# A change to a kernel

A Trainium2 kernel in raw Bass. Each change is traced through the code before it is run; then its result is given, and at the end why.

## The inputs

The reference program's inputs, by name, type and shape:

~~~text
x: float32 [4, 512, 512]
ctx_1024: float32 [4, 512, 256]
L0_xattn_in_proj_w: float32 [512, 256]
L0_xattn_conv_w: float32 [512, 4]
L0_xattn_conv_b: float32 [512]
L0_xattn_x_proj_w: float32 [48, 512]
L0_xattn_dt_proj_w: float32 [512, 16]
L0_xattn_dt_proj_b: float32 [512]
L0_xattn_A_log: float32 [512, 16]
L0_xattn_D: float32 [512]
L0_ffn_wa: float32 [512, 16]
L0_ffn_rg: float32 [16, 512, 256]
L0_ffn_rgb: float32 [16, 256]
L0_ffn_rw1: float32 [16, 512, 256]
L0_ffn_rb1: float32 [16, 256]
L0_ffn_rw2: float32 [16, 256, 512]
L0_ffn_rb2: float32 [16, 512]
L0_ffn_sg: float32 [2, 512, 256]
L0_ffn_sgb: float32 [2, 256]
L0_ffn_sw1: float32 [2, 512, 256]
L0_ffn_sb1: float32 [2, 256]
L0_ffn_sw2: float32 [2, 256, 512]
L0_ffn_sb2: float32 [2, 512]
~~~

## The kernel

This version passes the check below. Parts that the changes do not touch are left out, as marked.

~~~python
from contextlib import ExitStack
import concourse.bass as bass
from concourse import mybir
F32 = mybir.dt.float32
I32 = mybir.dt.int32
U32 = mybir.dt.uint32
ALU = mybir.AluOpType
ACT = mybir.ActivationFunctionType
AX_X = mybir.AxisListType.X
P = 128
BANK = 512
B, L, D = 4, 512, 512
DM, DI, DS, DR, DC = 256, 512, 16, 16, 4
E, SH, F, TOPK = 16, 2, 256, 2
T = B * L
NT = T // P
LT = L // P
EC = DI // P
KC = D // P
MC = DM // P
FC = F // P
STEPS = B * DS
NBLK = (T * TOPK + E * (P - 1)) // P
SLOTS = 3
RING = 4
XD = DR + 2 * DS
EPS = 1e-5
def kernel_body(nc, x, ctx_t, in_proj_t, conv_w, conv_b, x_proj_t, dt_proj_t, dt_b,
# ... lines 29 to 32 left out
    with ExitStack() as ctx:
        def sb(name, shape, dt=F32):
            return ctx.enter_context(nc.sbuf_tensor(name, shape, dt))
        def sem(name):
            return ctx.enter_context(nc.semaphore(name))
        ps = ctx.enter_context(nc.psum_tensor("ps", [P, 8, BANK], F32))
        r0 = sb("r0", [P, 10240])
        ru = sb("ru", [P, EC * T])
        rd = sb("rd", [P, EC * T])
        rt = sb("rt", [P, NT * DI])
        acc = sb("acc", [P, NT, DI])
        def view(region, start, *shape):
            n = 1
            for s in shape:
                n *= s
            v = region[:, start:start + n]
            if len(shape) == 2:
                v = v.rearrange("p (a b) -> p a b", b=shape[1])
            if len(shape) == 3:
                v = v.rearrange("p (a b c) -> p a b c", b=shape[1], c=shape[2])
            return v
# ... lines 54 to 56 left out
        delta = view(rd, 0, EC, T)
# ... lines 58 to 66 left out
        decay = view(r0, 0, 2, EC, L)
        state = view(r0, 4096, 2, EC, L)
        dbu_t = view(ru, 0, 2, LT, DI)
        MAC = LT - 1
        xb = (view(r0, 8192, LT, D), view(r0, 0, LT, D))
        xn = (view(r0, 6144, LT, D), view(r0, 2048, LT, D))
        gate = view(r0, 4096, EC, L)
        SIDE_BANK = (4, 5, 6, 7)
        xn_t = view(rd, 0, KC, T)
# ... lines 76 to 88 stand in the diff
        down_w = view(r0, SLOTS * KC * 2 * F, SLOTS, FC * D).rearrange("p s (c d) -> p s c d", c=FC)
        ident = sb("ident", [P, P])
        before = sb("before", [P, P])
# ... lines 92 to 98 left out
        nega = sb("nega", [P, EC, DS])
        bc = sb("bc", [P, NT, XD])
        bcol = sb("bcol", [P, 2, LT])
        wa_sb = sb("wa_sb", [P, KC, E])
# ... lines 103 to 109 stand in the diff
        shift = sb("shift", [P, 4])
        var_eps = sb("var_eps", [P, 4])
        stats2 = sb("stats2", [P, 4, 6])
# ... lines 113 to 124 left out
        pair = sb("pair", [P, TOPK, NT, 2])
        pad_i = sb("pad_i", [NBLK, P], I32)
        iota_i = sb("iota_i", [P, 48], I32)
        iota_f = sb("iota_f", [P, 48])
        tok_i = sb("tok_i", [P, NT], I32)
# ... lines 130 to 137 stand in the diff
        slot_base = sb("slot_base", [P, E])
        place = sb("place", [P, NT, E])
        picked = sb("picked", [P, TOPK, NT, E])
        slot_f = sb("slot_f", [P, TOPK, NT])
        slot = sb("slot", [P, TOPK, NT], U32)
        blk_cmp = sb("blk_cmp", [P, NBLK, E])
        blk_f = sb("blk_f", [P, NBLK])
        blk_e = sb("blk_e", [P, NBLK], I32)
        blk_new = sb("blk_new", [P, NBLK])
        blk_run = sb("blk_run", [P, NBLK])
        blk_load = sb("blk_load", [P, NBLK], I32)
        blk_slot = sb("blk_slot", [P, NBLK], I32)
        pair_r = sb("pair_r", [NBLK, P, 2])
# ... lines 151 to 174 stand in the diff
            return tensor[:, bass.ds(t, 1)].rearrange("p o n -> p (o n)")
        def since(eng, semaphore, count):
            if not (isinstance(count, int) and count <= 0):
                eng.wait_ge(semaphore, count)
        def wait_apart(eng, semaphore, count):
            eng.wait_ge(semaphore, count)
            eng.sem_inc(S["waits_passed"], 1)
        block = ctx.enter_context(nc.Block())
        ds = bass.ds
        @block.sync
        def _(sp):
            s = S
            sp.dma_start(inp_sb, in_proj_t).then_inc(s["loaded_first"], 16)
            sp.dma_start(convw_sb[:], conv_w).then_inc(s["loaded_first"], 16)
            sp.dma_start(convb_sb[:], conv_b).then_inc(s["loaded_first"], 16)
            for b in range(B):
                sp.dma_start(ctx_sb[:, :, b * L:(b + 1) * L], ctx_t[:, :, b * L:(b + 1) * L]).then_inc(s[f"ctx_{b}"], 16)
            sp.dma_start(xproj_sb[:], x_proj_t).then_inc(s["loaded_scan"], 16)
            sp.dma_start(dtproj_sb[:], dt_proj_t).then_inc(s["loaded_scan"], 16)
            sp.dma_start(dtb_sb[:], dt_b).then_inc(s["loaded_scan"], 16)
            sp.dma_start(dskip_sb[:], d_skip).then_inc(s["loaded_scan"], 16)
            sp.dma_start(nega[:], a_log).then_inc(s["loaded_scan"], 16)
            sp.dma_start(wa_sb[:], wa).then_inc(s["loaded_shared"], 16)
# ... lines 198 to 204 stand in the diff
            sp.dma_start(sup_sb, s_up).then_inc(s["loaded_shared"], 16)
            sp.wait_ge(s["mac_done"], MAC * STEPS)
            sp.dma_start(xb[1], x[1]).then_inc(s["x_odd"], 16)
            sp.dma_start(sdown_sb, s_down).then_inc(s["loaded_sdown"], 16)
            sp.dma_start(b1_all, r_b1.unsqueeze(0).to_broadcast([P, E, 2 * F])).then_inc(s["loaded_bias"], 16)
            for b in range(B):
# ... lines 211 to 223 left out
            def load(weights, r_weights, loaded, j, r):
# ... lines 225 to 227 left out
                sp.dma_start(weights[:, ds(slot_j, 1)], r_weights[ds(e, 1)], cond=new).then_inc(s[f"{loaded}_{r}"], 16)
# ... lines 229 to 232 left out
            def load_down(j, r):
                if not isinstance(j, int) or j >= SLOTS:
                    wait_apart(sp, s["o_ready"], j - SLOTS + 1)
                load(down_w, r_down, "down", j, r)
            load_up(0, 0)
            load_up(1, 1)
            load_up(2, 2)
            load_down(0, 0)
# ... lines 241 to 246 stand in the diff
            with sp.Fori(1, (NBLK - 2) // RING) as jj:
                for r in range(RING):
                    load_up(RING * jj + r + 2, (r + 2) % RING)
                    load_down(RING * jj + r, r)
            for j in range((NBLK - 2) // RING * RING, NBLK):
# ... lines 252 to 255 left out
        def _(pool):
            s = S
            pool.memset(ident[:], 0.0).then_inc(s["consts_zeroed"], 1)
# ... lines 259 to 261 left out
            pool.iota(pad_i[:], [[1, P]], base=T, channel_multiplier=0).then_inc(s["consts_zeroed"], 1)
# ... lines 263 to 272 left out
            pool.dma_start(xn_dram[T:T + P, :], no_rows).then_inc(s["pad_stored"], 16)
            pool.dma_start(out[T:T + P, :], no_rows).then_inc(s["pad_stored"], 16)
            pool.dma_start(pair_dram.rearrange("(j p) o -> j (p o)", p=P),
                           pair_r[:].rearrange("j p o -> j (p o)")).then_inc(s["id_zero"], 16)
            pool.tensor_copy(iota_f[:], iota_i[:]).then_inc(s["consts_made"], 1)
            pool.tensor_copy(tok_f[:], tok_i[:]).then_inc(s["consts_made"], 1)
            pool.wait_ge(s["loaded_scan"], 16 * 5)
            for ec in range(EC):
                pool.tensor_scalar(diag_d[:, ec], ident[:], dskip_sb[:, ec:ec + 1], 1.0, ALU.mult,
                                   ALU.mult).then_inc(s["diag_made"], 1)
            def less_lost(b):
# ... lines 284 to 286 left out
                pool.tensor_tensor(d, d, e_abs[:, b % 2], ALU.subtract).then_inc(s["relu_less"], 1)
            def delta_u(b):
                pool.wait_ge(s["delta_ready"], b + 1)
                pool.wait_ge(s["xd_ready"], b + 1)
                pool.wait_ge(s["dsk_ready"], LT * (b + 1))
                ub = u[:, :, b * L:(b + 1) * L]
                pool.tensor_tensor(ub, delta[:, :, b * L:(b + 1) * L], ub, ALU.mult).then_inc(s["du_made"], 1)
            less_lost(0)
            less_lost(1)
            delta_u(0)
            delta_u(1)
            def rstd_first(b):
                pool.wait_ge(s["ln1_var"], b + 1)
# ... lines 300 to 307 stand in the diff
            def turned_products(b, n, half):
                k = b * DS + n
                since(pool, s["dbu_ready"], EC * (k - 1))
                pool.tensor_copy(bcol[:, half], bc[:, b * LT:(b + 1) * LT, ds(n + DR, 1)].rearrange(
                    "p t o -> p (t o)")).then_inc(s["bcol_ready"], 1)
                wait_apart(pool, s["bcol_ready"], k + 1)
                for lt in range(LT):
                    pool.tensor_scalar(dbu_t[:, half, lt], du_t[:, b * LT + lt], bcol[:, half, lt:lt + 1],
                                       1.0, ALU.mult, ALU.mult).then_inc(s["dbut_ready"], 1)
            def add_product(b, n, half):
                k = b * DS + n
                wait_apart(pool, s["prod_made"], k + 1)
                since(pool, s["prod_added"], k)
                pool.tensor_tensor(acc[:, b * LT + MAC], acc[:, b * LT + MAC], prod[:, half], ALU.add).then_inc(s["prod_added"], 1)
            LAG = 3
            for b in range(B):
                for n in range(4):
                    turned_products(b, n, n % 2)
                    k = b * DS + n - LAG
                    if k >= 0:
                        add_product(k // DS, k % DS, k % 2)
                with pool.Fori(2, DS // 2) as nn:
                    for half in range(2):
                        turned_products(b, 2 * nn + half, half)
# ... lines 332 to 338 stand in the diff
                pool.wait_ge(s["ln2_var"], b + 1)
                pool.tensor_tensor(rstd2[:], var_eps2[:], minus_half[:], ALU.pow).then_inc(s["ln2_rstd"], 1)
            def base(b):
                for lt in range(LT):
                    t = b * LT + lt
                    pool.wait_ge(s["xn_ready"], t + 1)
                    pool.tensor_tensor(acc[:, t], acc[:, t], xn[b % 2][:, lt], ALU.add).then_inc(s["base_xn"], 1)
                    pool.wait_ge(s["base_xn"], t + 1)
                    pool.tensor_tensor(acc[:, t], acc[:, t], sb2_sb[:, 0], ALU.add).then_inc(s["base_ready"], 1)
# ... lines 348 to 355 left out
            pool.wait_ge(s["weights_ready"], TOPK)
            pool.wait_ge(s["id_zero"], 16)
            for k in range(TOPK):
                for t in range(NT):
                    pool.indirect_dma_start(out=pair_dram, out_offset=bass.IndirectOffsetOnAxis(slot[:, k, t:t + 1], 0),
                                            in_=pair[:, k, t, :], in_offset=None).then_inc(s["ids_stored"], 16)
# ... lines 362 to 365 left out
            pool.wait_ge(s["sh_ready"], SH * FC * B)
            def fetch(j):
                pool.indirect_dma_start(out=xg[:, j % RING], out_offset=None, in_=xn_dram,
                                        in_offset=bass.IndirectOffsetOnAxis(ids[:, j:j + 1], 0)).then_inc(
                                            s[f"xg_{j % RING}"], 16)
# ... lines 371 to 380 stand in the diff
            for j in range(NBLK):
                if j + RING < NBLK:
                    pool.wait_ge(s["xgt_ready"], j + 1)
                    fetch(j + RING)
                pool.wait_ge(s["y_ready"], j + 1)
                if j > 0:
                    pool.wait_ge(s["y_even" if j % 2 else "y_odd"], 16 * ((j + 1) // 2))
                pool.indirect_dma_start(out=out, out_offset=bass.IndirectOffsetOnAxis(ids[:, j:j + 1], 0),
                                        in_=y_sb[:, j % 2], in_offset=None, compute_op=ALU.add).then_inc(
                                            s["y_odd" if j % 2 else "y_even"], 16)
            pool.wait_ge(s["y_even"], 16 * ((NBLK + 1) // 2))
            pool.wait_ge(s["y_odd"], 16 * (NBLK // 2))
        @block.scalar
        def _(act):
            s = S
            act.wait_ge(s["loaded_scan"], 16 * 5)
            act.activation(nega[:], nega[:], ACT.Exp).then_inc(s["alog_exp"], 1)
            act.wait_ge(s["alog_exp"], 1)
            act.mul(nega[:], nega[:], -1.0).then_inc(s["nega_made"], 1)
            act.wait_ge(s["loaded_first"], 16 * 3)
            act.preload_act_table(ACT.Silu)
            def last_tap(i):
                act.wait_ge(s["proj_ready"], i + 1)
                since(act, s["u_ready"], i - 3)
                act.activation(conv[:, i % 4], ps[:, PROJ_BANK[i % 4]], ACT.Identity, bias=convb_sb[:, i % EC:i % EC + 1],
                               scale=convw_sb[:, i % EC, DC - 1:DC]).then_inc(s["conv_first"], 1)
# ... lines 407 to 438 left out
            def exponential(b):
# ... lines 440 to 446 left out
                act.activation(e_abs[:, b % 2], e_abs[:, b % 2], ACT.Exp, scale=-1.0).then_inc(s["exp_made"], 1)
            def logarithm(b):
                act.wait_ge(s["lost_made"], b + 1)
                act.activation(one_e[:, b % 2], one_e[:, b % 2], ACT.Ln).then_inc(s["ln_made"], 1)
            def copy_du(b):
                for lt in range(0, LT, 2):
                    t = b * LT + lt
                    act.wait_ge(s["dut_ready"], t + 1)
                    act.copy(du_t[:, t], ps[:, TURN_BANK[lt]]).then_inc(s["dut_copied_a"], 1)
# ... lines 456 to 469 left out
            copy_du(3)
            act.wait_ge(s["nega_made"], 1)
            act.wait_ge(s["delta_ready"], B)
# ... lines 473 to 479 stand in the diff
                since(act, s["prod_added"], k - 1)
                act.wait_ge(s["st_ready"], LT * (k + 1))
                act.activation(prod[:, half], ps[:, 4 + MAC], ACT.Copy,
                               scale=tile(bc, t)[:, ds(k % DS + DR + DS, 1)]).then_inc(s["prod_made"], 1)
# ... lines 484 to 493 left out
            def gates(b):
                act.wait_ge(s["ln1_ready"], b + 1)
                since(act, s["gt_ready"], LT * b)
                for ec in range(EC):
                    act.activation(gate[:, ec], xb[b % 2][:, ec], ACT.Silu, bias=shift[:, ec:ec + 1],
                                   scale=rstd[:, ec:ec + 1]).then_inc(s["gate_ready"], 1)
# ... lines 500 to 505 left out
            def gelu(i):
                q = i % (SH * FC)
                act.wait_ge(s["sh_ready"], i + 1)
                since(act, s["sy_ready"], i - 1)
                act.activation(sg[:, i % 2], ps[:, 2 * (i % 2)], ACT.Gelu,
                               bias=sbg_sb[:, q // FC, q % FC:q % FC + 1]).then_inc(s["sg_ready"], 1)
            def copy_logits(first, last):
# ... lines 513 to 527 stand in the diff
            gelu(0)
            gelu(1)
            turn_normed(1)
            gates(2)
            gelu(2)
            gelu(3)
            turn_normed(2)
            gates(3)
            copy_logits(0, B - 1)
            gelu(4)
            gelu(5)
            turn_normed(3)
            gelu(6)
# ... lines 541 to 555 stand in the diff
                act.copy(xg_t[:, half], ps[:, 4]).then_inc(s["xgt_copied"], 1)
            def hidden_gate(j, half):
                act.wait_ge(s["hb_ready"], j + 1)
                act.activation(hg[:, half], hb[:, half, 0:F], ACT.Gelu).then_inc(s["hg_ready"], 1)
            def turn_hidden(j, half):
# ... lines 561 to 570 stand in the diff
            turn_hidden(0, 0)
            turn_tokens(2, 0)
# ... lines 573 to 598 stand in the diff
            for i in range(NT):
                dve.wait_ge(s["conv_first"], i + 1)
                c, ec = conv[:, i % 4], i % EC
                for back in range(1, DC):
                    if back > 1:
                        dve.wait_ge(s["conv_tap"], (DC - 2) * i + back - 1)
                    dve.scalar_tensor_tensor(
                        out=c[:, back:L], in0=ps[:, PROJ_BANK[i % 4], 0:L - back],
                        scalar=convw_sb[:, ec, DC - 1 - back:DC - back], in1=c[:, back:L],
                        op0=ALU.mult, op1=ALU.add).then_inc(s["conv_done" if back == DC - 1 else "conv_tap"], 1)
            def one_and_lost(b):
# ... lines 610 to 612 left out
                dve.tensor_scalar(one_b, e_b, 1.0, None, ALU.add).then_inc(s["onep_made"], 1)
# ... lines 614 to 616 left out
            def less_lost(b):
# ... lines 618 to 620 left out
                dve.tensor_tensor(d, d, e_abs[:, b % 2], ALU.subtract).then_inc(s["relu_less_v"], 1)
            def add_logarithm(b):
                d = delta[:, :, b * L:(b + 1) * L]
                dve.wait_ge(s["ln_made"], b + 1)
                if b < 2:
                    dve.wait_ge(s["relu_less"], b + 1)
                else:
                    dve.wait_ge(s["relu_less_v"], b - 1)
                dve.tensor_tensor(d, one_e[:, b % 2], d, ALU.add).then_inc(s["delta_ready"], 1)
            def first_norm(b):
                dve.wait_ge(s["x_odd" if b % 2 else "x_even"], 16 * (b // 2 + 1))
                for ec in range(EC):
                    dve.bn_stats(stats[:, ec], xb[b % 2][:, ec]).then_inc(s["ln1_stat"], 1)
                dve.wait_ge(s["ln1_stat"], EC * (b + 1))
                for ec in range(EC):
                    dve.bn_aggr(meanvar[:, ec], stats[:, ec]).then_inc(s["ln1_aggr"], 1)
                dve.wait_ge(s["ln1_aggr"], EC * (b + 1))
                since(dve, s["gate_ready"], EC * b)
                dve.tensor_scalar(var_eps[:], meanvar[:, :, 1], EPS, None, ALU.add).then_inc(s["ln1_var"], 1)
                dve.wait_ge(s["ln1_rstd"], b + 1)
                dve.scalar_tensor_tensor(out=shift[:], in0=meanvar[:, :, 0], scalar=-1.0, in1=rstd[:],
                                         op0=ALU.mult, op1=ALU.mult).then_inc(s["ln1_ready"], 1)
            def copy_du(b):
                for lt in range(1, LT, 2):
                    t = b * LT + lt
                    dve.wait_ge(s["dut_ready"], t + 1)
                    dve.tensor_copy(du_t[:, t], ps[:, TURN_BANK[lt]]).then_inc(s["dut_copied_v"], 1)
            one_and_lost(0)
            one_and_lost(1)
            add_logarithm(0)
# ... lines 651 to 662 stand in the diff
            dve.wait_ge(s["bc_copied"], B)
# ... lines 664 to 674 stand in the diff
                    t = (k // DS) * LT + lt
                    dve.wait_ge(s["st_ready"], LT * k + lt + 1)
# ... lines 677 to 682 stand in the diff
            with dve.Fori(1, STEPS // 2) as kk:
                for half in range(2):
# ... lines 685 to 687 left out
            def gate_and_add(b, tiles):
                for lt in tiles:
                    t = b * LT + lt
                    dve.wait_ge(s["gt_ready"], t + 1)
                    dve.tensor_tensor(acc[:, t], ps[:, SIDE_BANK[lt]], acc[:, t], ALU.mult).then_inc(s["gated"], 1)
                    dve.wait_ge(s["gated"], t + 1)
                    dve.tensor_tensor(acc[:, t], acc[:, t], xb[b % 2][:, lt], ALU.add).then_inc(s["x1_ready"], 1)
                    dve.wait_ge(s["x1_ready"], t + 1)
                    dve.bn_stats(stats2[:, lt], acc[:, t]).then_inc(s["ln2_stat"], 1)
                    dve.wait_ge(s["ln2_stat"], t + 1)
                    dve.bn_aggr(meanvar2[:, lt], stats2[:, lt]).then_inc(s["ln2_aggr"], 1)
            def normed(b):
                dve.wait_ge(s["ln2_aggr"], LT * (b + 1))
                dve.tensor_scalar(var_eps2[:], meanvar2[:, :, 1], EPS, None, ALU.add).then_inc(s["ln2_var"], 1)
# ... lines 702 to 706 left out
                for lt in range(LT):
                    dve.tensor_scalar(xn[b % 2][:, lt], acc[:, b * LT + lt], meanvar2[:, lt, 0:1], rstd2[:, lt:lt + 1],
                                      ALU.subtract, ALU.mult).then_inc(s["xn_ready"], 1)
            def hidden_shared(i):
                q = i % (SH * FC)
                dve.wait_ge(s["sg_ready"], i + 1)
                since(dve, s["so_ready"], LT * (i // (SH * FC)))
                dve.scalar_tensor_tensor(out=sy_t[:, q], in0=ps[:, 2 * (i % 2) + 1],
                                         scalar=sb1_sb[:, q // FC, q % FC:q % FC + 1], in1=sg[:, i % 2],
                                         op0=ALU.add, op1=ALU.mult).then_inc(s["sy_ready"], 1)
            def add_shared(b):
                for lt in range(LT):
                    t = b * LT + lt
# ... lines 720 to 730 stand in the diff
                for t in range(NT):
                    dve.max(top[:, t], aff[:, t]).then_inc(s["top_made"], 1)
# ... lines 733 to 736 left out
                dve.tensor_copy(topf[:], topi[:, :, 0:TOPK]).then_inc(s["topf_made"], 1)
# ... lines 738 to 742 left out
                dve.wait_ge(s["hot_made"], TOPK)
                dve.tensor_tensor(member[:], hot[:, 0], hot[:, 1], ALU.add).then_inc(s["member_made"], 1)
            def weigh_pairs():
                dve.tensor_tensor(wsum[:], top[:, :, 0], top[:, :, 1], ALU.add).then_inc(s["wsum_made"], 1)
                dve.wait_ge(s["wsum_made"], 1)
                dve.reciprocal(wsum[:], wsum[:]).then_inc(s["wrec_made"], 1)
                dve.wait_ge(s["wrec_made"], 1)
# ... lines 750 to 761 stand in the diff
                dve.wait_ge(s["cnt_made"], 1)
                dve.tensor_tensor(full[:], cnt_blk[:].unsqueeze(2).to_broadcast([P, E, E]),
                                  iota_f[:, 0:E].unsqueeze(1).to_broadcast([P, E, E]), ALU.is_gt).then_inc(s["full_made"], 1)
                dve.wait_ge(s["full_made"], 1)
                dve.tensor_reduce(nblk[:], full[:], AX_X, ALU.add).then_inc(s["nblk_made"], 1)
                dve.wait_ge(s["nblk_made"], 1)
                dve.tensor_tensor_scan(blk_end[:], ones[:, 0:E], nblk[:], 0.0, ALU.mult, ALU.add).then_inc(s["end_made"], 1)
# ... lines 769 to 772 left out
                dve.scalar_tensor_tensor(out=place[:], in0=slot_base[:].unsqueeze(1).to_broadcast([P, NT, E]),
                                         scalar=float(P), in1=ps[:, SIDE_BANK[1], 0:NT * E].rearrange("p (t e) -> p t e", e=E),
                                         op0=ALU.mult, op1=ALU.add).then_inc(s["place_made"], 1)
                dve.wait_ge(s["place_made"], 1)
                for k in range(TOPK):
                    dve.tensor_tensor(picked[:, k], hot[:, k], place[:], ALU.mult).then_inc(s["picked_made"], 1)
                dve.wait_ge(s["picked_made"], TOPK)
                dve.tensor_reduce(slot_f[:], picked[:], AX_X, ALU.add).then_inc(s["slotf_made"], 1)
                dve.wait_ge(s["slotf_made"], 1)
                dve.tensor_copy(slot[:], slot_f[:]).then_inc(s["slots_ready"], 1)
                dve.tensor_tensor(blk_cmp[:], blk_end[:].unsqueeze(1).to_broadcast([P, NBLK, E]),
                                  iota_f[:, 0:NBLK].unsqueeze(2).to_broadcast([P, NBLK, E]), ALU.is_le).then_inc(s["blkc_made"], 1)
                dve.wait_ge(s["blkc_made"], 1)
                dve.tensor_reduce(blk_f[:], blk_cmp[:], AX_X, ALU.add).then_inc(s["blkf_made"], 1)
                dve.wait_ge(s["blkf_made"], 1)
                dve.tensor_scalar(blk_e[:], blk_f[:], float(E - 1), None, ALU.min).then_inc(s["blkm_made"], 1)
# ... lines 789 to 835 left out
            hidden_shared(10)
            hidden_shared(11)
# ... lines 838 to 848 stand in the diff
            add_shared(3)
            dve.wait_ge(s["blocks_ready"], 2)
            dve.wait_ge(s["loaded_bias"], 16)
            def hidden(j, half):
                e = dve.value_load(blk_e[0:1, ds(j, 1)], min_val=0, max_val=E - 1)
                dve.wait_ge(s["h_ready"], j + 1)
                dve.tensor_tensor(hb[:, half], ps[:, half], tile(b1_all, e), ALU.add).then_inc(s["hb_ready"], 1)
                since(dve, s["hyt_ready"], j - 1)
# ... lines 857 to 868 stand in the diff
            def project_in(b):
                pe.wait_ge(s[f"ctx_{b}"], 16)
                for ec in range(EC):
                    i = b * EC + ec
                    since(pe, s["conv_done"], i - 3)
# ... lines 874 to 877 left out
            def project_x(b):
# ... lines 879 to 884 left out
                for lt in range(LT):
# ... lines 886 to 890 left out
                    mm.then_inc(s["dsk_ready"], 1)
                    if lt == 1:
                        pe.wait_ge(s["xd_copied"], b + 1)
                        since(pe, s["bc_copied"], b)
                        for i in range(LT):
                            mm = pe.transpose(ps[:, 3, i * XD:(i + 1) * XD], x_dbl[0:XD, b, i * P:(i + 1) * P], ident[0:XD, 0:XD])
                        mm.then_inc(s["bc_ready"], 1)
            def project_dt(b):
                pe.wait_ge(s["xd_copied"], b + 1)
                for ec in range(EC):
                    since(pe, s["dt_read"], EC * (b - 1) + ec + 1)
# ... lines 902 to 908 stand in the diff
                for lt in range(LT):
                    t = b * LT + lt
                    since(pe, s["dut_copied_v" if lt % 2 else "dut_copied_a"], 2 * (b - 1) + lt // 2 + 1)
                    for ec in range(EC):
                        mm = pe.transpose(ps[:, TURN_BANK[lt], ec * P:(ec + 1) * P], u[:, ec, t * P:(t + 1) * P], ident[:])
                    mm.then_inc(s["dut_ready"], 1)
            pe.wait_ge(s["loaded_first"], 16 * 3)
            project_in(0)
            pe.wait_ge(s["loaded_scan"], 16 * 5)
# ... lines 918 to 932 left out
            pe.wait_ge(s["dut_copied_a"], NT // 2)
            pe.wait_ge(s["dut_copied_v"], NT // 2)
# ... lines 935 to 959 left out
            def turn_gates(b):
                pe.wait_ge(s["gate_ready"], EC * (b + 1))
                since(pe, s["xnt_copied"], LT * b)
                if b == B - 1:
                    pe.wait_ge(s["logits_copied"], 1)
                    pe.wait_ge(s["so_added"], LT)
# ... lines 966 to 982 left out
            def up_shared(i):
                b, q = i // (SH * FC), i % (SH * FC)
                e, fc = q // FC, q % FC
                pe.wait_ge(s["xnt_copied"], LT * (b + 1))
                since(pe, s["sy_ready"], i - 1)
                for part in range(2):
                    col = part * F + fc * P
                    for kc in range(KC):
# ... lines 991 to 998 stand in the diff
                    pe.wait_ge(s["loaded_sdown"], 16)
                    pe.wait_ge(s["xnt_copied"], LT * (B - 1))
                if b == 1:
                    pe.wait_ge(s["xnt_copied"], LT * B)
# ... lines 1003 to 1030 stand in the diff
                    mm = pe.matmul(ps[:, SIDE_BANK[0], 0:E], ones[:], member[:, t], start=(t == 0), stop=(t == NT - 1))
                mm.then_inc(s["count_ready"], 1)
                pe.matmul(ps[:, SIDE_BANK[1], 0:NT * E], before[:], member[:].rearrange("p t e -> p (t e)"), start=True, stop=False)
                for t in range(NT - 1):
# ... lines 1035 to 1041 stand in the diff
            turn_normed(0)
            up_shared(0)
            turn_gates(1)
            up_shared(1)
# ... lines 1046 to 1059 left out
            up_shared(7)
            down_shared(1)
            up_shared(8)
            up_shared(9)
            count_and_rank()
# ... lines 1065 to 1082 stand in the diff
            mm.then_inc(s["idst_ready"], 1)
            down_shared(3)
            pe.wait_ge(s["blocks_ready"], 2)
            pe.wait_ge(s["sy_ready"], SH * FC * B)
            pe.wait_ge(s["ids_ready"], 2)
            pe.wait_ge(s["so_added"], NT)
# ... lines 1089 to 1104 left out
            def turn_hidden(j, r):
                pe.wait_ge(s["hy_ready"], j + 1)
                since(pe, s["hyt_copied"], j - 1)
                for fc in range(FC):
                    mm = pe.transpose(ps[:, 2 + r % 2, fc * P:(fc + 1) * P], hy[:, r % 2, fc * P:(fc + 1) * P], ident[:])
                mm.then_inc(s["hyt_ready"], 1)
            def down(j, r, round_):
# ... lines 1112 to 1118 stand in the diff
                                   start=(fc == 0), stop=(fc == FC - 1))
                mm.then_inc(s["o_ready"], 1)
            def step(j, round_, r):
                up(j + 1, (r + 1) % RING, round_ + (r + 1) // RING)
# ... lines 1123 to 1187 left out
~~~

## The check

Each version is built for the chip and then run in the instruction-level simulator with its race detector on. The run must end, and the outputs must be finite and agree with the reference within bounds. A version can fail by a data race, a semaphore race, a deadlock, NaN or inf, wrong values, a read of memory that it has not written, or a refusal by the build. The simulator fills memory that was never written with NaN and refuses most reads of bytes that still belong to an earlier tile. The race detector takes semaphore waits and drains, with what follows from them, as order. Queue order serves between TensorE's matmuls and transposes, except in the row-tile case below; on another engine it does not order a compute instruction's write after an earlier compute instruction's read, whatever the distance. It also counts as data races, when nothing orders them, two engines on one PSUM bank and 32-partition quadrant, reads included; two matmuls from different row tiles of one tiling mode into one bank and quadrant; and two Pool instructions in which different Q7 cores both read or both write the same 16 partitions, the cores being counted from each operand's start partition. A wait on an engine's compute instruction covers its earlier compute instructions. Most reads of SBUF or PSUM bytes last written under another tensor's name are refused, padding included.

## Change 1, to the kernel above

~~~diff
--- before.py
+++ after.py
@@ -76,13 +76,14 @@
         sup_sb = view(ru, 4096, SH, KC * 2 * F).rearrange("p s (k f) -> p s k f", k=KC)
         sdown_sb = view(ru, 0, SH, FC * D).rearrange("p s (c d) -> p s c d", c=FC)
         sy_t = view(ru, 2048, SH * FC, L)
-        comb_t = view(r0, 9216, 2, 4, P)
         hb = view(rd, 0, 2, 2 * F)
         hg = view(rd, 1024, 2, F)
         hy = view(rd, 1536, 2, F)
         hy_t = view(rd, 2048, 2, F)
         y_sb = view(rd, 2560, 2, D)
+        yb = view(rd, 3584 + (RING + 2) * D, 2, D)
         b1_all = view(rt, 0, E, 2 * F)
+        b2_all = view(ru, 0, E, D)
         xg = view(rd, 3584, RING, D)
         xg_t = view(rd, 3584 + RING * D, 2, D)
         up_w = view(r0, 0, SLOTS, KC * 2 * F).rearrange("p s (k f) -> p s k f", k=KC)
@@ -103,7 +104,6 @@
         sbg_sb = sb("sbg_sb", [P, SH, FC])
         sb1_sb = sb("sb1_sb", [P, SH, FC])
         sb2_sb = sb("sb2_sb", [P, SH, D])
-        rb2_sb = sb("rb2_sb", [E, D])
         stats = sb("stats", [P, 4, 6])
         meanvar = sb("meanvar", [P, 4, 2])
         rstd = sb("rstd", [P, 4])
@@ -130,8 +130,6 @@
         tok_f = sb("tok_f", [P, NT])
         hot = sb("hot", [P, TOPK, NT, E])
         member = sb("member", [P, NT, E])
-        comb_parts = sb("comb_parts", [P, TOPK, NT, E])
-        comb = sb("comb", [P, NT, E])
         full = sb("full", [P, E, E])
         nblk = sb("nblk", [P, E])
         blk_end = sb("blk_end", [P, E])
@@ -151,24 +149,24 @@
         ids = sb("ids", [P, NBLK], U32)
         row_w = sb("row_w", [P, NBLK])
         names = """
-        waits_passed loaded_first loaded_scan loaded_bias loaded_shared loaded_sdown id_zero
+        waits_passed loaded_first loaded_scan loaded_bias loaded_b2 loaded_shared loaded_sdown id_zero
         ctx_0 ctx_1 ctx_2 ctx_3
         consts_zeroed consts_made diag_made alog_exp nega_made
         proj_ready conv_first conv_tap conv_done u_ready
         xd_ready xd_copied bc_ready bc_copied dt_ready dt_read abs_made exp_made onep_made lost_made
-        ln_made relu_less relu_less_v delta_ready du_made dut_ready dut_copied_a dut_copied_v dsk_ready dsk_copied
-        decay_ready bcol_ready dbut_ready dbu_ready state_ready st_ready mac_done prod_made prod_added
+        ln_made relu_less relu_less_v delta_ready du_made du_last dut_ready dut_copied_a dut_copied_v dsk_ready dsk_copied
+        decay_zeroed decay_ready bcol_ready dbut_ready dbu_ready state_ready st_ready mac_done prod_made prod_added
         x_even x_odd ln1_stat ln1_aggr ln1_var ln1_rstd ln1_ready gate_ready gt_ready gated x1_ready
         ln2_stat ln2_aggr ln2_var ln2_rstd xn_ready xnt_ready xnt_copied base_xn base_ready logits_ready
         xn_even_stored xn_odd_stored b2s_made
         logits_copied aff_ready top_made topi_made topf_made hot_made member_made rank_ready count_ready
         cnt_made full_made nblk_made end_made base_made place_made picked_made slotf_made slots_ready
-        wsum_made wrec_made weights_ready comb_part comb_ready combt_ready combt_copied
+        wsum_made wrec_made weights_ready
         blkc_made blkf_made blkm_made new_made run_made blocks_ready pair_made ids_stored ids_loaded idst_ready ids_ready
         base_stored pad_stored weights_moved
-        sh_ready sg_ready sy_ready so_ready so_added b2_ready b2_added
+        sh_ready sg_ready sy_ready so_ready so_added
         up_0 up_1 up_2 up_3 down_0 down_1 down_2 down_3 xg_0 xg_1 xg_2 xg_3 xgt_ready xgt_copied h_ready
-        hb_ready hg_ready hy_ready hyt_ready hyt_copied o_ready y_ready y_even y_odd
+        hb_ready hg_ready hy_ready hyt_ready hyt_copied o_ready yb_ready y_ready y_even y_odd
         """.split()
         S = {n: sem(n) for n in names}
         def tile(tensor, t):
@@ -198,7 +196,6 @@
             sp.dma_start(sbg_sb[:], s_bg).then_inc(s["loaded_shared"], 16)
             sp.dma_start(sb1_sb[:], s_b1).then_inc(s["loaded_shared"], 16)
             sp.dma_start(sb2_sb[:], s_b2.unsqueeze(0).to_broadcast([P, SH, D])).then_inc(s["loaded_shared"], 16)
-            sp.dma_start(rb2_sb[:], r_b2).then_inc(s["loaded_shared"], 16)
             sp.wait_ge(s["u_ready"], NT)
             sp.dma_start(xb[0], x[0]).then_inc(s["x_even"], 16)
             sp.wait_ge(s["dut_ready"], NT)
@@ -241,6 +238,10 @@
             sp.wait_ge(s["ids_stored"], 16 * TOPK * NT)
             sp.dma_start(pair_r[:].rearrange("j p o -> j (p o)"),
                          pair_dram.rearrange("(j p) o -> j (p o)", p=P)).then_inc(s["ids_loaded"], 16)
+            sp.wait_ge(s["sh_ready"], SH * FC * B)
+            sp.dma_start(b2_all[:, E // 2:E], r_b2[E // 2:E].unsqueeze(0).to_broadcast([P, E // 2, D])).then_inc(s["loaded_b2"], 16)
+            sp.wait_ge(s["so_ready"], NT)
+            sp.dma_start(b2_all[:, 0:E // 2], r_b2[0:E // 2].unsqueeze(0).to_broadcast([P, E // 2, D])).then_inc(s["loaded_b2"], 16)
             for j in range(1, RING):
                 load_up(j + 2, (j + 2) % RING)
                 load_down(j, j)
@@ -300,8 +301,7 @@
                 since(pool, s["gate_ready"], EC * b)
                 pool.tensor_tensor(rstd[:], var_eps[:], minus_half[:], ALU.pow).then_inc(s["ln1_rstd"], 1)
             rstd_first(0)
-            for b in range(2, B):
-                delta_u(b)
+            delta_u(2)
             pool.wait_ge(s["dut_copied_a"], NT // 2)
             pool.wait_ge(s["dut_copied_v"], NT // 2)
             pool.wait_ge(s["bc_copied"], B)
@@ -332,7 +332,7 @@
                         add_product(b, 2 * nn + half - LAG, 1 - half)
             for n in range(DS - LAG, DS):
                 add_product(B - 1, n, n % 2)
-            pool.wait_ge(s["loaded_shared"], 16 * 6)
+            pool.wait_ge(s["loaded_shared"], 16 * 5)
             pool.tensor_tensor(sb2_sb[:, 0], sb2_sb[:, 0], sb2_sb[:, 1], ALU.add).then_inc(s["b2s_made"], 1)
             pool.wait_ge(s["b2s_made"], 1)
             def rstd_second(b):
@@ -371,10 +371,7 @@
             for j in range(RING):
                 fetch(j)
             for t in range(NT):
-                if t < NT - LT:
-                    pool.wait_ge(s["b2_added"], t + 1)
-                else:
-                    pool.wait_ge(s["so_added"], t + 1)
+                pool.wait_ge(s["so_added"], t + 1)
                 pool.dma_start(out[t * P:(t + 1) * P, :], acc[:, t]).then_inc(s["base_stored"], 16)
             pool.wait_ge(s["ids_ready"], 2)
             pool.wait_ge(s["base_stored"], 16 * NT)
@@ -473,7 +470,7 @@
             def decays(k, half):
                 for ec in range(EC):
                     since(act, s["state_ready"], EC * (k - 2) + ec + 1)
-                    act.activation(decay[:, half, ec], delta[:, ec, ds((k // DS) * L, L)], ACT.Exp,
+                    act.activation(decay[:, half, ec, 1:L], delta[:, ec, ds((k // DS) * L + 1, L - 1)], ACT.Exp,
                                    scale=nega[:, ec, ds(k % DS, 1)]).then_inc(s["decay_ready"], 1)
             def product(k, half):
                 t = (k // DS) * LT + MAC
@@ -513,15 +510,10 @@
                 act.wait_ge(s["logits_ready"], LT * last)
                 act.copy(aff[:, LT * first:LT * last].rearrange("p t e -> p (t e)"),
                          ps[:, SIDE_BANK[0], LT * first * E:LT * last * E]).then_inc(s["logits_copied"], 1)
-            def turn_weights(r):
-                act.wait_ge(s["combt_ready"], r + 1)
-                if r >= 2:
-                    act.wait_ge(s["b2_ready"], LT * (r - 1))
-                act.copy(comb_t[0:E, r % 2].rearrange("p t n -> p (t n)"), ps[0:E, SIDE_BANK[r % 2]]).then_inc(s["combt_copied"], 1)
             act.preload_act_table(ACT.Silu)
             act.wait_ge(s["mac_done"], MAC * STEPS)
             act.wait_ge(s["prod_added"], STEPS)
-            act.wait_ge(s["loaded_shared"], 16 * 6)
+            act.wait_ge(s["loaded_shared"], 16 * 5)
             gates(0)
             turn_normed(0)
             gates(1)
@@ -541,15 +533,8 @@
             copy_logits(B - 1, B)
             act.wait_ge(s["logits_copied"], 2)
             act.activation(aff[:], aff[:], ACT.Sigmoid).then_inc(s["aff_ready"], 1)
-            for i in range(7, 13):
+            for i in range(7, 16):
                 gelu(i)
-            turn_weights(0)
-            turn_weights(1)
-            gelu(13)
-            turn_weights(2)
-            gelu(14)
-            turn_weights(3)
-            gelu(15)
             def turn_tokens(j, half):
                 act.wait_ge(s["xgt_ready"], j + 1)
                 since(act, s["h_ready"], j - 1)
@@ -561,10 +546,10 @@
                 act.wait_ge(s["hyt_ready"], j + 1)
                 act.copy(hy_t[:, half], ps[:, 2 + half, 0:F]).then_inc(s["hyt_copied"], 1)
             def block_result(j, half, pair):
-                act.wait_ge(s["o_ready"], j + 1)
+                act.wait_ge(s["yb_ready"], j + 1)
                 if not (isinstance(pair, int) and pair <= 0):
                     wait_apart(act, s["y_odd" if half else "y_even"], 16 * pair)
-                act.activation(y_sb[:, half], ps[:, 6 + half], ACT.Copy, scale=row_w[:, ds(j, 1)]).then_inc(s["y_ready"], 1)
+                act.activation(y_sb[:, half], yb[:, half], ACT.Copy, scale=row_w[:, ds(j, 1)]).then_inc(s["y_ready"], 1)
             turn_tokens(0, 0)
             turn_tokens(1, 1)
             hidden_gate(0, 0)
@@ -573,26 +558,26 @@
             hidden_gate(1, 1)
             turn_hidden(1, 1)
             turn_tokens(3, 1)
-            block_result(0, 0, 0)
             for j in (2, 3):
                 hidden_gate(j, j % 2)
                 turn_hidden(j, j % 2)
                 turn_tokens(j + 2, j % 2)
-                block_result(j - 1, (j - 1) % 2, (j - 1) // 2)
+                block_result(j - 2, j % 2, 0)
             with act.Fori(2, (NBLK - 3) // 2) as jj:
                 for half in range(2):
                     j = 2 * jj + half
                     hidden_gate(j, half)
                     turn_hidden(j, half)
                     turn_tokens(j + 2, half)
-                    block_result(j - 1, 1 - half, jj - 1 if half == 0 else jj)
+                    block_result(j - 2, half, jj - 1)
             for j in range(NBLK - 3, NBLK):
                 hidden_gate(j, j % 2)
                 turn_hidden(j, j % 2)
                 if j + 2 < NBLK:
                     turn_tokens(j + 2, j % 2)
-                block_result(j - 1, (j - 1) % 2, (j - 1) // 2)
-            block_result(NBLK - 1, (NBLK - 1) % 2, (NBLK - 1) // 2)
+                block_result(j - 2, j % 2, (j - 2) // 2)
+            for j in range(NBLK - 2, NBLK):
+                block_result(j, j % 2, j // 2)
         @block.vector
         def _(dve):
             s = S
@@ -651,12 +636,15 @@
             one_and_lost(2)
             less_lost(2)
             add_logarithm(1)
-            first_norm(0)
             one_and_lost(3)
             less_lost(3)
+            first_norm(0)
             add_logarithm(2)
             copy_du(0)
             add_logarithm(3)
+            dve.wait_ge(s["delta_ready"], B)
+            dve.tensor_tensor(u[:, :, (B - 1) * L:T], delta[:, :, (B - 1) * L:T], u[:, :, (B - 1) * L:T],
+                              ALU.mult).then_inc(s["du_last"], 1)
             copy_du(1)
             copy_du(2)
             copy_du(3)
@@ -664,11 +652,13 @@
             dve.wait_ge(s["dsk_copied"], NT)
             def scans(k, half):
                 since(dve, s["st_ready"], LT * (k - 1))
-                for ec in range(EC):
-                    dve.wait_ge(s["decay_ready"], EC * k + ec + 1)
-                    dve.wait_ge(s["dbu_ready"], EC * k + ec + 1)
-                    dve.tensor_tensor_scan(state[:, half, ec], decay[:, half, ec], ps[:, ec], 0.0, ALU.mult,
-                                           ALU.add).then_inc(s["state_ready"], 1)
+                for ec in range(0, EC, 2):
+                    dve.wait_ge(s["decay_ready"], EC * k + ec + 2)
+                    dve.wait_ge(s["dbu_ready"], EC * k + ec + 2)
+                    dve.tensor_tensor_scan(state[:, half, ec:ec + 2].rearrange("p e l -> p (e l)"),
+                                           decay[:, half, ec:ec + 2].rearrange("p e l -> p (e l)"),
+                                           ps[:, ec:ec + 2].rearrange("p e l -> p (e l)"), 0.0, ALU.mult,
+                                           ALU.add).then_inc(s["state_ready"], 2)
             def sums(k):
                 since(dve, s["mac_done"], MAC * k)
                 for lt in range(MAC):
@@ -677,6 +667,9 @@
                     dve.scalar_tensor_tensor(
                         out=tile(acc, t), in0=ps[:, 4 + lt], scalar=tile(bc, t)[:, ds(k % DS + DR + DS, 1)],
                         in1=tile(acc, t), op0=ALU.mult, op1=ALU.add).then_inc(s["mac_done"], 1)
+            for half in range(2):
+                dve.memset(decay[:, half, :, 0:1], 0.0).then_inc(s["decay_zeroed"], 1)
+            dve.wait_ge(s["decay_zeroed"], 2)
             scans(0, 0)
             scans(1, 1)
             sums(0)
@@ -720,11 +713,6 @@
                     dve.wait_ge(s["so_ready"], t + 1)
                     dve.wait_ge(s["base_ready"], t + 1)
                     dve.tensor_tensor(acc[:, t], ps[:, 6 + lt % 2], acc[:, t], ALU.add).then_inc(s["so_added"], 1)
-            def add_biases(b):
-                for lt in range(LT):
-                    t = b * LT + lt
-                    dve.wait_ge(s["b2_ready"], t + 1)
-                    dve.tensor_tensor(acc[:, t], ps[:, 6 + lt % 2], acc[:, t], ALU.add).then_inc(s["b2_added"], 1)
             def pick_experts():
                 dve.wait_ge(s["consts_made"], 7)
                 dve.wait_ge(s["aff_ready"], 1)
@@ -750,12 +738,6 @@
                 dve.tensor_copy(pair[:, :, :, 0], tok_f[:].unsqueeze(1).to_broadcast([P, TOPK, NT])).then_inc(s["pair_made"], 1)
                 for k in range(TOPK):
                     dve.tensor_tensor(pair[:, k, :, 1], top[:, :, k], wsum[:], ALU.mult).then_inc(s["weights_ready"], 1)
-                dve.wait_ge(s["weights_ready"], TOPK)
-                for k in range(TOPK):
-                    dve.tensor_tensor(comb_parts[:, k], hot[:, k], pair[:, k, :, 1].unsqueeze(2).to_broadcast([P, NT, E]),
-                                      ALU.mult).then_inc(s["comb_part"], 1)
-                dve.wait_ge(s["comb_part"], TOPK)
-                dve.tensor_tensor(comb[:], comb_parts[:, 0], comb_parts[:, 1], ALU.add).then_inc(s["comb_ready"], 1)
             def place_pairs():
                 dve.wait_ge(s["count_ready"], 1)
                 dve.tensor_scalar(cnt_blk[:], ps[:, SIDE_BANK[0], 0:E], 1.0 / P, None, ALU.mult).then_inc(s["cnt_made"], 1)
@@ -838,11 +820,8 @@
             add_shared(2)
             hidden_shared(12)
             hidden_shared(13)
-            add_biases(0)
             hidden_shared(14)
-            add_biases(1)
             hidden_shared(15)
-            add_biases(2)
             dve.wait_ge(s["idst_ready"], 1)
             dve.tensor_copy(ids[:], ps[:, SIDE_BANK[0], 0:NBLK]).then_inc(s["ids_ready"], 1)
             dve.tensor_copy(row_w[:], ps[:, SIDE_BANK[0], NBLK:2 * NBLK]).then_inc(s["ids_ready"], 1)
@@ -857,12 +836,24 @@
                 dve.wait_ge(s["hg_ready"], j + 1)
                 dve.wait_ge(s["hb_ready"], j + 1)
                 dve.tensor_tensor(hy[:, half], hg[:, half], hb[:, half, F:2 * F], ALU.mult).then_inc(s["hy_ready"], 1)
+            def add_bias(j, half):
+                e = dve.value_load(blk_e[0:1, ds(j, 1)], min_val=0, max_val=E - 1)
+                since(dve, s["y_ready"], j - 1)
+                dve.wait_ge(s["o_ready"], j + 1)
+                dve.tensor_tensor(yb[:, half], ps[:, 6 + half], tile(b2_all, e), ALU.add).then_inc(s["yb_ready"], 1)
             hidden(0, 0)
             hidden(1, 1)
-            with dve.Fori(1, NBLK // 2) as jj:
+            dve.wait_ge(s["loaded_b2"], 16 * 2)
+            for j in (2, 3):
+                hidden(j, j % 2)
+                add_bias(j - 2, j % 2)
+            with dve.Fori(2, NBLK // 2) as jj:
                 for half in range(2):
                     hidden(2 * jj + half, half)
+                    add_bias(2 * jj + half - 2, half)
             hidden(NBLK - 1, (NBLK - 1) % 2)
+            for j in range(NBLK - 3, NBLK):
+                add_bias(j, j % 2)
         @block.tensor
         def _(pe):
             s = S
@@ -902,7 +893,10 @@
                     pe.matmul(ps[:, DT_BANK[ec]], dtproj_sb[:, ec * P:(ec + 1) * P], x_dbl[0:DR, b],
                               start=True, stop=True).then_inc(s["dt_ready"], 1)
             def turn_du(b):
-                pe.wait_ge(s["du_made"], b + 1)
+                if b < B - 1:
+                    pe.wait_ge(s["du_made"], b + 1)
+                else:
+                    pe.wait_ge(s["du_last"], 1)
                 if b == 0:
                     pe.wait_ge(s["dsk_copied"], NT)
                     pe.wait_ge(s["bc_copied"], B)
@@ -991,8 +985,6 @@
                         mm = pe.matmul(ps[:, 2 * (i % 2) + part], sup_sb[:, e, kc, col:col + P], xn_t[:, kc, b * L:(b + 1) * L],
                                        start=(kc == 0), stop=(kc == KC - 1))
                 mm.then_inc(s["sh_ready"], 1)
-            def bias_product(t, first):
-                return pe.matmul(ps[:, 6 + t % 2], comb_t[0:E, t // LT % 2, t % LT], rb2_sb[:], start=first, stop=True)
             def down_shared(b):
                 pe.wait_ge(s["sy_ready"], SH * FC * (b + 1))
                 if b == 0:
@@ -1003,28 +995,10 @@
                 for lt in range(LT):
                     t = b * LT + lt
                     since(pe, s["so_added"], t - 1)
-                    if b == B - 1:
-                        pe.wait_ge(s["b2_added"], LT * (B - 1))
                     for q in range(SH * FC):
                         mm = pe.matmul(ps[:, 6 + lt % 2], sy_t[:, q, lt * P:(lt + 1) * P], sdown_sb[:, q // FC, q % FC, :],
-                                       start=(q == 0), stop=(q == SH * FC - 1 and b < B - 1))
-                    if b == B - 1:
-                        mm = bias_product(t, False)
+                                       start=(q == 0), stop=(q == SH * FC - 1))
                     mm.then_inc(s["so_ready"], 1)
-            def turn_weights(r):
-                pe.wait_ge(s["comb_ready"], 1)
-                pe.wait_ge(s["place_made"], 1)
-                since(pe, s["combt_copied"], r - 1)
-                for i in range(LT):
-                    mm = pe.matmul(ps[0:E, SIDE_BANK[r % 2], i * P:(i + 1) * P], comb[:, LT * r + i], ident[:], start=True, stop=True)
-                mm.then_inc(s["combt_ready"], 1)
-            def biases(b):
-                pe.wait_ge(s["combt_copied"], b + 1)
-                pe.wait_ge(s["so_added"], LT * (B - 1))
-                for lt in range(LT):
-                    t = b * LT + lt
-                    since(pe, s["b2_added"], t - 1)
-                    bias_product(t, True).then_inc(s["b2_ready"], 1)
             def count_and_rank():
                 pe.wait_ge(s["member_made"], 1)
                 for t in range(NT):
@@ -1035,7 +1009,7 @@
                     mm = pe.matmul(ps[:, SIDE_BANK[1], (t + 1) * E:NT * E], ones[:],
                                    member[:, t:t + 1].to_broadcast([P, NT - 1 - t, E]), start=False, stop=(t == NT - 2))
                 mm.then_inc(s["rank_ready"], 1)
-            pe.wait_ge(s["loaded_shared"], 16 * 6)
+            pe.wait_ge(s["loaded_shared"], 16 * 5)
             pe.wait_ge(s["mac_done"], MAC * STEPS)
             pe.wait_ge(s["prod_made"], STEPS)
             turn_gates(0)
@@ -1065,18 +1039,9 @@
             up_shared(10)
             up_shared(11)
             down_shared(2)
-            up_shared(12)
-            turn_weights(0)
-            turn_weights(1)
-            up_shared(13)
-            biases(0)
-            turn_weights(2)
-            up_shared(14)
-            biases(1)
-            turn_weights(3)
-            up_shared(15)
-            biases(2)
-            pe.wait_ge(s["combt_copied"], B)
+            for i in range(12, 16):
+                up_shared(i)
+            pe.wait_ge(s["place_made"], 1)
             pe.wait_ge(s["ids_loaded"], 16)
             for o in range(2):
                 mm = pe.transpose(ps[:, SIDE_BANK[0], o * NBLK:(o + 1) * NBLK], pair_r[:, :, o], ident[0:NBLK, 0:NBLK])
@@ -1112,7 +1077,7 @@
                 slot_j = pe.value_load(blk_slot[0:1, ds(j, 1)], min_val=0, max_val=SLOTS - 1)
                 pe.wait_ge(s["hyt_copied"], j + 1)
                 pe.wait_ge(s[f"down_{r}"], 16 * (round_ + 1))
-                since(pe, s["y_ready"], j - 1)
+                since(pe, s["yb_ready"], j - 1)
                 for fc in range(FC):
                     mm = pe.matmul(ps[:, 6 + r % 2], hy_t[:, r % 2, fc * P:(fc + 1) * P],
                                    down_w[:, ds(slot_j, 1), fc, :].rearrange("p o d -> p (o d)"),
~~~

### Trace

1. Hunks in order:
 - Views: `comb_t` leaves r0. `yb` is added at rd 6656 and `b2_all` at ru 0.
 - Tiles `rb2_sb`, `comb_parts` and `comb` go. Semaphore names change.
 - SP: one shared load fewer; two `b2_all` loads after `ids_loaded`.
 - Pool: only `delta_u(2)` follows `rstd_first(0)`; `loaded_shared` count 80; base stores wait only on `so_added`.
 - ACT: `decay` written in columns 1:L; `turn_weights` gone; `block_result` reads `yb` one block later.
 - DVE: `first_norm(0)` moved; last `u *= delta` added; paired scans with increment 2; `decay` column 0 memset; `add_biases` and comb gone; `add_bias` added.
 - PE: `du_last` wait; bias matmuls gone; `place_made` wait; `down` waits on `yb_ready`.

2. Space. `ru` holds EC*T = 8192 words and `b2_all` is 16*512 = 8192, an exact fit. `yb` covers 3584+6*512 = 6656 to 7680 of rd's 8192; `xg` ends at 5632 and `xg_t` at 6656. No overlap inside the block phase, and the tile total shrinks.

3. Do the b2 loads overwrite live data? The upper half is ru 4096..8192, exactly `sup_sb`. Its reader is `up_shared`, and SP waits `sh_ready` 2*2*4 = 16, the last one. The lower half holds `sdown_sb` (0..2048) and `sy_t` (2048..4096), read by `down_shared`; SP waits `so_ready` 16. Both DMAs increment `loaded_b2` and DVE waits for the full 32; the Trainium skill's DMA page warns that two DMAs in flight on one semaphore can fill each other's count. Could SP block itself? `down_shared(3)` needs `ids_loaded`, issued earlier on SP, while the load delayed behind these waits is the one for block 3. No cycle.

4. `loaded_shared` counts wa, sbg, sb1, sb2 and sup: 5 loads, 80. The printed waits on Pool, ACT and PE all became 16*5.

5. Last product on DVE. It waits `delta_ready` 4, but Pool's `delta_u` also waited `xd_ready` and `dsk_ready`. Can PE still be reading `u` of batch 3? DVE's `copy_du(0)` comes first and waits `dut_ready` 2 and 4; PE's `turn_du(0)` waits `dsk_copied` NT before those transposes. PE's x projections and skip matmuls are therefore complete. `turn_du(3)` waits `du_last`, and the copy that needs it, DVE's `copy_du(3)`, follows the product. SP's reload of ru waits `dut_ready` 16, behind that. Ordered.

6. `first_norm(0)` now follows `one_and_lost(3)`. Its waits had ordered `add_logarithm(1)`'s read of `one_e[:, 1]` before `one_and_lost(3)` writes it. Is that order lost? The b = 2 case has the same shape in the old code: `add_logarithm(0)` stands directly before `one_and_lost(2)`, with both on half 0. The wait must lie in left-out lines (610 to 612, or `exponential` at 440 to 446). A body indexed by b serves b = 3 alike, though the line itself is unseen. `rstd_first(0)` on Pool follows `delta_u(1)`, which needs `delta_ready` 2, already issued by DVE. No cycle.

7. Column 0 of `decay`. DVE memsets two halves and waits `decay_zeroed` 2 before `scans(0, 0)`. ACT writes 1:L only, disjoint bytes, so its early start does not conflict. Earlier tenants of r0 0..4096: DVE has waited `delta_ready` 4, so its own earlier reads are covered. Nothing rewrites column 0 until `xb[1]`, after all of `mac_done`.

8. Paired scan, k = 0, ec = 0. It waits `decay_ready` 2 and `dbu_ready` 2, then scans 1024 elements over banks 0 and 1. At element 512 the factor is 0, so the state restarts from its input: the value of a separate scan. The Trainium skill's advanced-details page says one instruction may read multiple PSUM banks. At ec = 2, waits are 4 and 4. `state_ready` becomes 2, then 4. ACT's `decays(2, 0)` asks 1 and gets 2, when both rows have been read; ec = 1 asks 2, ec = 2 asks 3 and sees 4. At k = 63 the total is 256, as before. PE's own waits on this semaphore are left out, but per-ec thresholds are met by the pair that contains them.

9. Is an increment of 2 legal on a DVE instruction? The Trainium skill's overview says compute semaphores increment by 1, without saying that a builder refuses 2. This remains a risk; the value accounting itself is right.

10. Comb removal. Bank 4 for the id transposes was guarded by `combt_copied`; now `place_made` covers DVE's reads of banks 4 and 5, with `cnt_made` earlier on DVE. `down_shared(3)` at t = 12 waits `so_added` 11, so bank 6 from t = 10 is read. The stop flag is q = 3 in every batch. The removed `weights_ready` wait on DVE guarded only comb's reads; Pool keeps its own wait.

11. Bias values. The old base added the sum of weight times b2; the new result is row_w*(o + b2[e]), with e from the same `blk_e[j]`. Algebraically equal. `yb` is written by DVE before ACT reads it. ACT's read of `row_w` is ordered because `yb_ready` comes from DVE, its writer. `add_bias` has one PSUM and one SBUF input, which is legal. `xn_t` in rd is dead, since `o_ready` covers every earlier PE read.

12. Block counts: NBLK = 6128//128 = 47. ACT: j = 2, 3 give results 0, 1; the loop j = 4..43 gives 2..41; the tail gives 42, 43, 44, then 45, 46. For j = 20, result 18 waits `y_even` 16*9: nine earlier even scatters, 0 to 16. Right. DVE: biases 0, 1; the loop j = 4..45 gives 2..43; then 44, 45, 46.

13. Reuse. `add_bias(10)` waits `y_ready` 9, so ACT has read block 8's `yb` half. `down(10)` waits `yb_ready` 9, so bank 6 from block 8 is free. Deadlock? `add_bias(8)` follows `hidden(10)`, which needs gate 10 on ACT, behind result 7 and token copy 11; result 7 needs `add_bias(7)`, before `hidden(10)` on DVE. PE's `down(10)` needs `hy` 10 anyway. Pool's `fetch(12)` needs `y_ready` 8 from scatter 7, and result 7 is issued in ACT's trip 9, before tokens 12 are copied in trip 10. PE's exact step body is left out, but hidden 9 is needed only before tokens 12. No cycle is visible.

14. Base stores wait `so_added`, the final base now, and scatters still wait `base_stored`. Forecast: a pass. The riskiest new access is the b2 load over `sy_t` and `sdown_sb`, closed by `sp.wait_ge(s["so_ready"], NT)`. Remaining doubt lies in the increment of 2 and in the unseen lines of step 6.

Verdict before the run: it passes the check (chance of passing: 80 in 100).

### Result

The version passed the check.

## Why change 1 passed

A near version deadlocked:

~~~text
DeadlockException: Deadlock detected!
simulate(): machine quiescent with 8 timeline(s) still parked — deadlock:
  Core 0: ACT waits for DVE, DVE waits for ACT.
  The program has branches, so an instruction said to be still to come may never run.
  Core 0: ACT is stuck at I-2925 (Activation, kernel.py:552): yb_ready (Sem237) is 0 and must be >= 1. DVE I-3868 (TensorTensor, kernel.py:843) would add 1, but comes 6 instructions after I-3856, where DVE is stuck; 6 more instructions would add to it.
[cut]
~~~

From that version to this one (the hunks that bear on the fault; 3 others are left out):

~~~diff
--- before.py
+++ after.py
@@ -559,10 +559,9 @@
             turn_hidden(1, 1)
             turn_tokens(3, 1)
-            block_result(0, 0, 0)
             for j in (2, 3):
                 hidden_gate(j, j % 2)
                 turn_hidden(j, j % 2)
                 turn_tokens(j + 2, j % 2)
-                block_result(j - 1, (j - 1) % 2, (j - 1) // 2)
+                block_result(j - 2, j % 2, 0)
             with act.Fori(2, (NBLK - 3) // 2) as jj:
                 for half in range(2):
@@ -571,5 +570,5 @@
                     turn_hidden(j, half)
                     turn_tokens(j + 2, half)
-                    block_result(j - 1, 1 - half, jj - 1 if half == 0 else jj)
+                    block_result(j - 2, half, jj - 1)
             for j in range(NBLK - 3, NBLK):
                 hidden_gate(j, j % 2)
@@ -577,6 +576,7 @@
                 if j + 2 < NBLK:
                     turn_tokens(j + 2, j % 2)
-                block_result(j - 1, (j - 1) % 2, (j - 1) // 2)
-            block_result(NBLK - 1, (NBLK - 1) % 2, (NBLK - 1) // 2)
+                block_result(j - 2, j % 2, (j - 2) // 2)
+            for j in range(NBLK - 2, NBLK):
+                block_result(j, j % 2, j // 2)
         @block.vector
         def _(dve):
~~~

The easiest place to break is the order between ACT and DVE at the first blocks. DVE runs `hidden(j, j % 2)` and only then `add_bias(j - 2, j % 2)`, so `add_bias(0)` stands behind `hidden(2)`, whose `dve.wait_ge(s["hg_ready"], j + 1)` asks 3. ACT supplies that in `hidden_gate(2)`.

In the passing version ACT runs `hidden_gate(j, j % 2)` first and `block_result(j - 2, j % 2, 0)` last, so gate 2 precedes the wait for `yb_ready` 1. In the loop, trip j issues gate j before it asks for bias j - 2, and the tail keeps this distance.

The near version had `block_result(0, 0, 0)` before the `(2, 3)` loop. The message shows ACT at I-2925 with `yb_ready` 0 and needing 1, while DVE's I-3868, which would add 1, comes 6 instructions after I-3856, where DVE is stuck. I-3856 is likely the `hg_ready` wait or its consumer in `hidden(2)`; the message does not name its line. Every later `block_result(j - 1, ...)` had the same one-block lag.

The deciding rule comes from the code: each engine runs its own stream, and both streams waited on something behind the other's wait. The 3 left-out hunks are not printed; what they do alone is not run.

On a chip. No chip run of this version is shown, and a pass in the simulator leaves that open.

The trace in hindsight. Step 13 decided it: result 7 needs `add_bias(7)`, which precedes `hidden(10)`. It tested a middle trip, not the start where the near version stopped.

False steps:
- 3: "the load delayed behind these waits is the one for block 3". `load_down(1, 1)` also stands behind them; still no cycle, since `down_shared(3)` needs neither.
- 13: "hidden 9 is needed only before tokens 12". ACT's trip 9 runs `hidden_gate(9)`, needing `hb_ready` 10, before tokens 11, and `add_bias(7)` also follows `hidden(9)`.

Step 6 guessed at left-out lines for `one_e`; steps 7 and 13 also lean on left-out views and PE bodies. The pass settles, for the checker only, the increment of 2 and the order in step 6.

To carry over. When a result gains an extra hop through another engine that runs it several blocks late, write both engines' queues for the first blocks and check that the consumer's wait comes after everything the producer's queue needs from it.
